# A change to a kernel

A Trainium2 kernel in raw Bass for eight cores. Each change is traced through the code before it is run; then its result is given, and at the end why.

## The inputs

From the reference program:

~~~python
kernel_name = 'mk_decoder_postln_d2_seqx_r4_b2f7f0'
~~~

The reference program's inputs, by name, type and shape, before any split over the cores:

~~~text
x: float32 [2, 1024, 256]
ctx_1024: float32 [2, 77, 256]
fside_1x16xSxS2_0: float32 [1, 16, 1024, 77]
mask_Bx1xSxS2_ik1: int32 [2, 1, 1024, 77]
L0_attn_gamma_h: float32 [256]
L0_attn_wq_h: float32 [256, 512]
L0_attn_wkv_h: float32 [256, 1024]
L0_attn_wo_h: float32 [512, 256]
L0_attn_ln_g: float32 [256]
L0_attn_ln_b: float32 [256]
L0_attn_wqkv_l: float32 [256, 1536]
L0_attn_wo_l: float32 [512, 256]
L0_attn_rt_q: float32 [256]
L0_attn_rt_kv: float32 [256]
L0_xattn_Wq: float32 [256, 256]
L0_xattn_bq: float32 [256]
L0_xattn_Wk: float32 [256, 256]
L0_xattn_bk: float32 [256]
L0_xattn_Wv: float32 [256, 256]
L0_xattn_bv: float32 [256]
L0_xattn_Wo: float32 [256, 256]
L0_ffn_fast_b: float32 [16, 16]
L0_ffn_w_fc: float32 [1024, 256]
L0_ffn_w_proj: float32 [256, 1024]
L0_ffn_u: float32 [1024, 16]
L0_ffn_v: float32 [16, 256]
L0_ffn_gate: float32 []
L1_attn_qkv_w: float32 [768, 256]
L1_attn_temperature: float32 [16, 1, 1]
L1_attn_proj_w: float32 [256, 256]
L1_attn_proj_b: float32 [256]
L1_xattn_w_out: float32 [256, 256]
L1_ffn_v_first: float32 [4, 512, 256]
L1_ffn_capital_shares: float32 [3]
L1_ffn_ln1_w: float32 [256]
L1_ffn_ln1_b: float32 [256]
L1_ffn_ln2_w: float32 [256]
L1_ffn_ln2_b: float32 [256]
L1_ffn_Wr: float32 [256, 256]
L1_ffn_Wv: float32 [256, 256]
L1_ffn_Wo: float32 [256, 256]
L1_ffn_Ws: float32 [256, 256]
L1_ffn_K_rwkv: float32 [2, 256, 1024]
L1_ffn_V_rwkv: float32 [2, 1024, 256]
L1_ffn_conf_rwkv: float32 [2, 256]
L1_ffn_W1: float32 [256, 256]
L1_ffn_W2: float32 [256, 256]
L1_ffn_W3: float32 [256, 256]
L1_ffn_conf_trans: float32 [256]
L1_ffn_w_diff: float32 [256]
L1_ffn_W_aff: float32 [256, 3]
L1_ffn_W_bridge: float32 [256, 256]
~~~

## The kernel

This version passes the check below. Parts that the changes do not touch are left out, as marked.

~~~python
from contextlib import ExitStack
import concourse.bass as bass
from concourse import mybir
F32 = mybir.dt.float32
FR = mybir.dt.float32r
BF16 = mybir.dt.bfloat16
I32 = mybir.dt.int32
ALU = mybir.AluOpType
ACT = mybir.ActivationFunctionType
AXX = mybir.AxisListType.X
P = 128
B, N, D = 2, 1024, 256
T = N // P
U = T // 2
DC = D // P
NC = 512
NH = N // NC
CORES = 8
CPB = CORES // B
NO = N // CPB
TO = NO // P
# ... lines 22 to 24 left out
PAIRS = H0 * DH // P
# ... lines 26 to 28 left out
WIN = 64
S2 = 77
HG = 4
HID = 1024
HT = HID // P
RANK = 16
LRK = 96
COMB = 6
ROWS = COMB * DK + 1
WP = PAIRS * (T + 2)
WD = WP // 2
LEAD = 3
# ... lines 41 to 46 stand in the diff
FIRST_CONSTS = 4
MASK_CONSTS = 6
CONSTS = 18
ONCE = 10
class Ring:
    def __init__(self, name, banks, full, free):
        self.name, self.banks, self.full, self.free = name, banks, full, free
    def bank(self, k):
        return self.banks[k % len(self.banks)]
def decoder(nc, a, out):
    ctx = ExitStack()
    with ctx:
# ... lines 59 to 62 left out
        X = sb("X", [T, D])
        with ExitStack() as space:
            OHT = space.enter_context(nc.sbuf_tensor("OHT", [P, NSEL // P, N], FR))
        XN = sb("XN", [T, D])
        XT = sb("XT", [2, DC, NP], FR)
        XO = sb("XO", [TO, D])
        XOT = sb("XOT", [DC, NO])
        quarter = sb("quarter", [U])
# ... lines 71 to 77 left out
        ident = sb("ident", [P])
        identb = sb("identb", [P], BF16)
        ones = sb("ones", [P])
# ... lines 81 to 128 left out
        W2P = overlay("W2P", 22016, [HT, D])
        W1P = overlay("W1P", 24064, [DC, HID])
        uW = overlay("uW", 18944, [HT, LRK])
# ... lines 132 to 134 left out
        SQ = overlay("SQ", 0, [NH, 2, HT, NC])
# ... lines 136 to 174 left out
        W2T, W1T = r(22016, HT, D), r(24064, DC, HID)
        sum1, sum2, sc1 = r(12288, HID), r(33280, D), r(12288, HID)
        above1, above2 = r(0, HID), r(26624, HT // 2, D)
        lr_v, lr_fb, lr_u = r(17408, D, parts=RANK), r(17664, RANK, parts=RANK), r(17920, HID, parts=RANK)
        lr_us, lr_z = r(21120, HT, RANK), r(21248, DC, RANK)
        sc1c, inv1c = r(21280, HT), r(21288, HT)
# ... lines 181 to 191 left out
        QS = R[:, 20480:20480 + 776 * 4].bitcast(BF16).rearrange("p (r s h c) -> p r s h c", r=2, s=2, h=H)
# ... lines 193 to 212 left out
        Vrw = r(24576, 2, HT, D)
# ... lines 214 to 218 left out
        He = r(0, 2, HT, NO)
        PS = ctx.enter_context(nc.psum_tensor("PS", [P, 8, 512], F32))
        bk = [PS[:, i, :] for i in range(8)]
        def ring(name, banks):
            return Ring(name, banks, sem(f"{name}_full"), sem(f"{name}_free"))
        A = ring("act_bank", [bk[i] for i in (0, 1, 2, 3)])
        V = ring("dve_bank", [bk[i] for i in (4, 5, 6, 7)])
        SR = ring("score_bank", [PS[:, i:i + 2, :] for i in (4, 6)])
        TR = ring("probT_bank", [bk[i] for i in (1, 2)])
        OR = ring("wout_bank", [bk[i] for i in (0, 3)])
        SS = ring("silu_bank", [PS[:, 2 * i:2 * i + 2, :] for i in range(3)])
        SO = ring("values_bank", [bk[6], bk[7]])
        S1 = ring("self_bank", [PS[:, 2 * i:2 * i + 2, :] for i in range(3)])
        O1 = ring("sout_bank", [bk[6]])
        R1 = ring("den_bank", [bk[7]])
# ... lines 234 to 253 left out
        qh_ready = sem("qh_ready")
# ... lines 255 to 261 left out
        ld_low = sem("ld_low")
# ... lines 263 to 272 left out
        xn_ready = sem("xn_ready")
# ... lines 274 to 279 left out
        e_norm = sem("e_norm")
# ... lines 281 to 302 left out
        ld_x = [sem(f"ld_x{u}") for u in range(U)]
        ld_bias = [sem("ld_bias0"), sem("ld_bias1")]
        marks = {}
# ... lines 306 to 314 left out
        class Eng:
# ... lines 316 to 322 left out
            def job(self, q):
                return self.n.get(q.name, 0)
            def bank(self, q):
                return q.bank(self.job(q) - 1)
            def take(self, q):
                self.n[q.name] = self.job(q) + 1
                return self.job(q)
            def claim(self, q):
                self.n[q.name] = self.job(q) + 1
                return self.job(q) > len(q.banks)
            def space(self, q):
                return self.job(q) - len(q.banks)
            def total(self, q, k=None):
                return self.job(q) if k is None else k
# ... lines 337 to 340 left out
            return v.unsqueeze(2).to_broadcast([P, H, n, DK])
        def heads(buf, i):
            return buf[:, D * i:D * i + D].rearrange("p (h d) -> p h d", h=H)
        @block.tensor
        def _(pe):
            mm = pe.matmul
            pe.wait_ge(const_ready, FIRST_CONSTS)
            g = Eng(pe)
            xn = [0]
            def accumulate(dst, pairs, first=True, last=True):
                for i, (lhsT, rhs) in enumerate(pairs):
                    ins = mm(dst, lhsT, rhs, start=(first and i == 0), stop=(last and i == len(pairs) - 1))
# ... lines 353 to 364 stand in the diff
                                           src[:, 2 * u + j, P * c:P * c + P], ident[:])
                ins.then_inc(q.full, 1)
# ... lines 367 to 376 stand in the diff
                ins.then_inc(A.full, 1)
            def xo(c, t):
                return XOT[:, c, P * t:P * t + P]
            def xt(i, c, t):
                return XT[:, i, c, PAD + P * t:PAD + P * t + P]
            def xh(i, c, n):
                return XT[:, i, c, PAD + NC * n:PAD + NC * n + NC]
            def project(w, rhs):
                return [pair for c in range(DC) for pair in split3(lambda i: w(i, c), lambda i: rhs(i, c))]
            def mark(name, q):
                marks.setdefault(name, []).append(g.job(q))
            def routes(k):
                for n in range(NH):
                    if g.claim(V):
                        pe.wait_ge(V.free, g.space(V))
                    accumulate(g.bank(V), [(rtb[:, k, c], xT0[:, c, NC * n:NC * n + NC]) for c in range(DC)]).then_inc(V.full, 1)
                mark("srow", V)
            def columns_of(k):
                pe.wait_ge(V.free, g.total(V, marks["srow"][k]))
                if g.claim(V):
                    pe.wait_ge(V.free, g.space(V))
                for t in range(T):
# ... lines 399 to 406 stand in the diff
            turn(2, XN, A)
            columns_of(0)
            turn(3, XN, A)
            for n in range(NH):
                pe.wait_ge(xt_ready, U // NH * (n + 1))
                for m in range(2 * PAIRS):
                    if n == 0 and m % PAIRS == 0:
                        if m:
                            routes(1)
                        pe.wait_ge(wqkv_split, m // PAIRS + 1)
                    if (n, m) == (1, 0):
                        columns_of(1)
# ... lines 419 to 429 left out
            mark("v1", V)
            banks = []
            for k in range(4):
# ... lines 433 to 435 left out
                banks.append(s)
            pe.wait_ge(xs_split, 1)
            for t in range(T):
                pe.wait_ge(oh_ready, (t + 1))
                for k in range(2):
                    for c in range(DC):
                        for i in range(2):
                            ins = mm(banks[2 * k + c][:, 0:NSEL], XS[:, i, t, P * c:P * c + P], OH[:, t % 4, k],
# ... lines 444 to 450 left out
                for h in range(2):
                    ins = pe.transpose(s[:, 256 * h + P * (t % 2):256 * h + P * (t % 2) + P],
                                       OH[:, t % 4, 0, P * h:P * h + P].bitcast(F32), ident[:])
                if t % 2 == 1:
                    ins.then_inc(A.full, 1)
                    mark("oh", A)
            pe.wait_ge(abs_sum, 2)
            for rhs in (sum1[:, 0:NC], sum1[:, NC:HID], sum2):
                if g.claim(A):
                    pe.wait_ge(A.free, g.space(A))
                mm(g.bank(A)[:, 0:rhs.shape[1]], ones[:], rhs, start=True, stop=True).then_inc(A.full, 1)
                mark("scale", A)
# ... lines 463 to 475 left out
            mark("hv", V)
# ... lines 477 to 479 left out
            def scores(k):
# ... lines 481 to 484 left out
                for j in range(2):
                    p = 2 * (k % 2) + j
                    if i >= T:
                        for e in range(2):
                            rows = slice(DH * e, DH * e + DH)
                            ins = mm(s[:, e, j], hqT[rows, p, P * (i - T):P * (i - T) + P], hk(p)[rows], start=True, stop=True)
                        continue
                    for w in range(2):
# ... lines 493 to 495 left out
                        for e in range(2):
                            rows = slice(DH * e, DH * e + DH)
                            ins = mm(s[WIN * w:WIN * w + WIN, e, j, lo:hi], qT[rows, p, q:q + WIN],
                                     kT[rows, p, P * i + lo:P * i + hi], start=True, stop=True)
                for w in range(2):
                    if k < 2:
                        blocks = [(0, 3 * WIN), (0,)][w]
                    else:
                        blocks = [(), (3 * WIN,) if i == T - 1 else ()][w]
                    for b in blocks:
                        for e in range(2):
                            ins = mm(s[WIN * w:WIN * w + WIN, e, :, b:b + WIN], identb[:, 0:WIN], unseen[:], start=True, stop=True)
# ... lines 508 to 517 stand in the diff
                                           E[:, i % 2, 2 * p + e, P * c:P * c + P], ident[:])
                ins.then_inc(TR.full, 1)
            def wout(k):
                i, p = k // PAIRS, k % PAIRS
                if p == 0:
                    if g.claim(OR):
                        pe.wait_ge(OR.free, g.space(OR))
                    wbank[0] = g.bank(OR)
                pe.wait_ge(TR.free, g.total(TR, k + 1))
                for c in range(2):
                    for e in range(2):
                        h = DH * (2 * p + e)
                        v = V1[:, i + c, h:h + DH] if i < T else hv[:, c, h:h + DH]
                        ins = mm(wbank[0][64 * e:64 * e + 64, P * p:P * p + P], v, PT[:, k % 3, 2 * e + c],
                                 start=(c == 0), stop=(c == 1))
                ins.then_inc(pt_used, 1)
            def project_context():
                pe.wait_ge(SR.free, WD)
                pe.wait_ge(ld_once, 16 * ONCE)
                pe.wait_ge(ld_ctx, 32)
                if g.claim(V):
                    pe.wait_ge(V.free, g.space(V))
                s = g.bank(V)
                for m in range(DC):
                    accumulate(s[:, P * m:P * m + S2], [(xw[:, 1, c, P * m:P * m + P], ctxT[:, c]) for c in range(DC)])
                accumulate(s[0:S2, 256:512], [(ctxT[:, c], xw[:, 2, c]) for c in range(DC)]).then_inc(V.full, 1)
            wbank = [None]
# ... lines 545 to 550 stand in the diff
                    continue
                for j in (2 * k, 2 * k + 1):
                    probs(j)
                    if j >= 1:
                        wout(j - 1)
            wout(WP - 1)
            pe.wait_ge(OR.free, g.total(OR))
            if g.claim(A):
                pe.wait_ge(A.free, g.space(A))
            s = g.bank(A)
            for h in range(2):
# ... lines 562 to 571 stand in the diff
                s = g.bank(V)
                for j in range(2):
                    t = 2 * u + j
                    accumulate(s[:, D * j:D * j + D],
                               [pair for p in range(PAIRS) for pair in split3(
                                   lambda i: (oTH, oTL)[i][:, p, P * t:P * t + P], lambda i: woP[:, i, p])], last=False)
                    if t == 0:
                        pe.wait_ge(A.free, g.total(A, marks["ho"][0]))
                    ins = accumulate(s[:, D * j:D * j + D],
                                     [(OHT[:, h, P * t:P * t + P], hoP[:, i, h]) for h in range(2) for i in range(2)], first=False)
# ... lines 582 to 608 stand in the diff
            for i in range(2):
                if g.claim(A):
                    pe.wait_ge(A.free, g.space(A))
                s = g.bank(A)
                for j in range(4):
                    ins = pe.transpose(s[0:LRK, P * j:P * j + P], uW[:, 4 * i + j].bitcast(F32), ident[:])
                ins.then_inc(A.full, 1)
            pe.wait_ge(kb_split, 1)
            slot = [None]
            def silu_scores(i):
                n = i // (2 * DC)
                units = []
                for k in (2 * i, 2 * i + 1):
                    if g.claim(SS):
                        pe.wait_ge(SS.free, g.space(SS))
                    units.append((g.bank(SS),) + pair_heads(k))
                for p, (w, q) in enumerate(((0, qH), (0, qL), (1, qH))):
                    for s, m, heads in units:
                        for e, j in enumerate(heads):
                            rows = slice(32 * (j // 2), 32 * (j // 2) + 32)
                            ins = mm(s[0:S2, e], kbP[rows, w, m, j], q[rows, m, NC * n:NC * n + NC], start=(p == 0), stop=(p == 2))
                        if p == 2:
                            ins.then_inc(SS.full, 1)
            def silu_out(i):
                if i % 2 == 0:
# ... lines 634 to 639 stand in the diff
                    for e, j in enumerate(heads):
                        c = 32 * (j // 2)
# ... lines 642 to 661 stand in the diff
                for j in range(2):
                    t = 2 * u + j
                    ins = accumulate(s[:, D * j:D * j + D], [(oTx[:, c, P * t:P * t + P], xw[:, 3, c]) for c in range(DC)])
# ... lines 665 to 680 stand in the diff
                    accumulate(s, [(W1P[:, c, P * m:P * m + P], xh(i, c, n)) for c in range(DC) for i in range(2)], last=False)
                    if m == 0:
                        pe.wait_ge(V.free, g.total(V, marks["z"][n]))
                    mm(s, uS[0:LRK, P * m:P * m + P], zS[0:LRK, NC * n:NC * n + NC], start=False, stop=True).then_inc(A.full, 1)
                    mark("relu", A)
            own_turned = []
            for u in range(U):
                if u == U - 1:
                    turn(0, X)
                if g.claim(V):
                    pe.wait_ge(V.free, g.space(V))
                s = g.bank(V)
                pe.wait_ge(sq_ready, (HT * (u // 2 + 1)))
                for j in range(2):
                    q = P * (2 * (u % 2) + j)
# ... lines 696 to 702 stand in the diff
                src = QS[:, i % 2, 1] if i < T else QS[:, i - T, 0]
                for hh in range(2):
                    if g.claim(A):
                        pe.wait_ge(A.free, g.space(A))
                    s = g.bank(A).bitcast(BF16)
                    for h in range(8):
                        ins = pe.transpose(s[0:ROWS, P * h:P * h + P], src[:, 8 * hh + h], identb[:])
                    ins.then_inc(A.full, 1)
                mark("split", A)
            def project_kv(t):
                pe.wait_ge(V.free, g.total(V, marks["turn"][t // 2 - U]))
                if g.claim(V):
                    pe.wait_ge(V.free, g.space(V))
                accumulate(g.bank(V), project(lambda i, c: xt(i, c, t), lambda i, c: wkv1P[:, i, c])).then_inc(V.full, 1)
                mark("qk", V)
            def project_q():
# ... lines 719 to 727 left out
                mark("qk", V)
            for t in range(T + TO + 2):
                if t < T:
                    project_kv(t)
                if t == T - 2:
                    pe.wait_ge(own_ready, 1)
                    turn_own(XO)
                    own_turned.append(g.job(A))
# ... lines 736 to 742 left out
            def self_scores(k):
# ... lines 744 to 747 left out
                for j in range(4):
                    h = 4 * hg + j
                    ins = mm(s[:, j], KT[0:ROWS, h, P * kt:P * kt + P], QT[0:ROWS, h], start=True, stop=True)
                ins.then_inc(S1.full, 1)
            def self_out(k):
                hg, kt = units[k]
                if kt == 0:
                    if g.claim(O1):
                        pe.wait_ge(O1.free, g.space(O1))
                    slot[0] = g.bank(O1)
                pe.wait_ge(S1.free, g.total(S1, k + 1))
                for j in range(4):
                    ins = mm(slot[0][32 * j:32 * j + 32, 0:NO], V32[:, kt, 4 * hg + j], Pb[:, k % 4, j],
# ... lines 761 to 763 left out
                mark("pb", S1)
            def spread(i):
# ... lines 766 to 768 left out
                mm(g.bank(R1)[:, 0:NO], selden[:], OS, start=True, stop=True).then_inc(R1.full, 1)
# ... lines 770 to 777 left out
            self_scores(1)
            for k in range(len(units)):
                if k + 2 < len(units):
                    self_scores(k + 2)
                self_out(k)
                if k % T == 2 and k > T:
                    spread(k // T - 1)
            assert len(units) % len(S1.banks) == 2
            g.claim(PJ)
            pe.wait_ge(S1.free, len(units) - 2)
            project_groups(0, 1)
            spread(HG - 1)
# ... lines 790 to 797 stand in the diff
            def cross_scores(t):
                for m in range(DC):
                    for hh in range(2):
                        if g.claim(V):
                            pe.wait_ge(V.free, g.space(V))
                        s = g.bank(V)
                        mm(s[:, 0:4 * S2], xo(m, t), kblk1[:, m, 4 * hh:4 * hh + 4].rearrange("p h k -> p (h k)"),
                           start=True, stop=True).then_inc(V.full, 1)
            def cross_probs(t, half):
                pe.wait_ge(sc_exp, 2 * t + half + 1)
                for i in (2 * half, 2 * half + 1):
                    if g.claim(A):
                        pe.wait_ge(A.free, g.space(A))
                    s = g.bank(A)
                    for h in range(4):
                        ins = pe.transpose(s[0:S2, P * h:P * h + P], SC[:, t, 4 * i + h], ident[:])
                    ins.then_inc(A.full, 1)
                mark("cp", A)
            def cross_values(t):
# ... lines 817 to 819 left out
                for h in range(H):
                    if h % 8 == 0:
                        pe.wait_ge(A.free, g.total(A, marks["cp"][2 * t + h // 8]))
                    m, j = h // 8, 32 * ((h % 8) // 2)
                    ins = mm(s[j:j + 32, P * m:P * m + P], vpad1[:, h], PTx[:, t, h], start=(h % 2 == 0), stop=(h % 2 == 1))
                ins.then_inc(V.full, 1)
                mark("ov", V)
            def turn_sums(t):
# ... lines 828 to 831 left out
                for c in range(DC):
                    ins = pe.transpose(s[:, P * c:P * c + P], RX[:, t, 8 * c:8 * c + 8].rearrange("p h d -> p (h d)"), ident[:])
                ins.then_inc(A.full, 1)
                mark("rt1", A)
# ... lines 836 to 840 left out
            cross_values(0)
            turn_sums(0)
            cross_probs(1, 1)
            cross_values(1)
            turn_sums(1)
            pe.wait_ge(ld_wout, 16)
            if g.claim(V):
                pe.wait_ge(V.free, g.space(V))
            s = g.bank(V)
            for j in range(TO):
                pe.wait_ge(V.free, g.total(V, marks["ov"][j]))
                ins = accumulate(s[:, D * j:D * j + D], [(oT1[:, c, P * j:P * j + P], w_out[:, c]) for c in range(DC)])
# ... lines 853 to 872 stand in the diff
                pe.wait_ge(A.free, g.space(A))
            state = g.bank(A)
            accumulate(state[:, 0:NO], [(w7[:, Ws, c, 0:P], own(c)) for c in range(DC)])
            pe.wait_ge(V.free, g.total(V))
            if g.claim(V):
                pe.wait_ge(V.free, g.space(V))
            s = g.bank(V)
            for j in range(TO):
                ins = accumulate(s[:, D * j:D * j + D], [(G[:, c, P * j:P * j + P], w7[:, Wo, c]) for c in range(DC)])
            ins.then_inc(V.full, 1)
            accumulate(state[:, NO:2 * NO], [(w7[:, Ws, c, P:2 * P], own(c)) for c in range(DC)]).then_inc(A.full, 1)
            mark("st", A)
# ... lines 885 to 899 stand in the diff
                    ins.then_inc(A.full, 1)
                    mark("expert_relu", A)
            if g.claim(V):
                pe.wait_ge(V.free, g.space(V))
            s = g.bank(V)
            for t in range(TO):
                ins = accumulate(s[:, 8 * t:8 * t + 7], [(xo(c, t), gatew[:, c, 0:7]) for c in range(DC)])
            ins.then_inc(V.full, 1)
            wide(V, W1, own)
            for x in range(2):
                pe.wait_ge(sq_ready, NH * HT + HT // 2 * (x + 1))
                if g.claim(V):
                    pe.wait_ge(V.free, g.space(V))
                s = g.bank(V)
                for j in range(TO):
                    ins = accumulate(s[:, D * j:D * j + D], [(He[:, x, k, P * j:P * j + P], Vrw[:, x, k]) for k in range(HT)])
                ins.then_inc(V.full, 1)
            mark("expert", V)
# ... lines 918 to 924 left out
            mark("end", V)
# ... lines 926 to 928 left out
        def _(sp):
            g = Eng(sp)
            for u in range(U):
                sp.dma_start(X[:, 2 * u:2 * u + 2], a["x"][256 * u:256 * u + 256, :].rearrange("(t p) d -> p t d", p=P)).then_inc(ld_x[u], 16)
# ... lines 933 to 938 left out
            for dst, src in (
# ... lines 940 to 949 left out
            ):
                sp.dma_start(dst, src).then_inc(ld_once, 16)
# ... lines 952 to 954 left out
            for dst, src in ((lr_v, a["v"]), (lr_u, a["uT"]), (lr_fb, a["fbT"])):
                sp.dma_start(dst, src).then_inc(ld_low, 16)
            sp.wait_ge(V.full, g.total(V, marks["l0"][0]))
            sp.dma_start(maskI, a["maskT"]).then_inc(ld_mask, 16)
            sp.wait_ge(SO.full, NH * DC)
# ... lines 960 to 976 left out
            sp.wait_ge(xn_ready, 4 * U + 5)
            sp.dma_start(out.rearrange("(t p) d -> p t d", p=P), XO[:]).then_inc(st_out, 16)
            sp.wait_ge(st_out, 16)
        @block.gpsimd
        def _(pool):
# ... lines 982 to 989 left out
            seq(pool.memset(ones[:], 1.0))
            seq(pool.memset(nhalf[:], -0.5))
            seq(pool.memset(ident[:], 0.0))
            sel(ident[:], ALU.not_equal, 1.0, 0, [[-1, P]], 1)
# ... lines 994 to 996 left out
            def rstd_unit(u=None, n=2):
                k = norm[0]
                norm[0] += 1
                u = k % U if u is None else u
                pool.wait_ge(ve_ready, (k + 1))
                pool.tensor_tensor(rstd[:, 2 * u:2 * u + n], ve[:, 2 * u:2 * u + n], nhalf[:, 0:n], ALU.pow).then_inc(rstd_ready, 1)
            for u in range(U):
# ... lines 1004 to 1031 left out
            pool.wait_ge(V.full, g.total(V, marks["srow"][1]))
# ... lines 1033 to 1039 left out
            for k in range(WD):
                pool.wait_ge(rs_ready, (k + 1))
                i, h = k // 2, 4 * (k % 2)
                pool.tensor_tensor(E[:, i % 2, h:h + 4], E[:, i % 2, h:h + 4],
                                         rs[:, i % 2, h:h + 4].unsqueeze(2).to_broadcast([P, 4, KEYS]), ALU.mult).then_inc(e_norm, 1)
                if k == 2:
                    pool.wait_ge(ld_wheavy, 64)
                    pool.wait_ge(V.full, g.total(V, marks["hv"][0]))
# ... lines 1048 to 1062 left out
            pool.wait_ge(TR.full, g.total(TR, WP))
# ... lines 1064 to 1066 left out
            for u in range(U):
# ... lines 1068 to 1071 left out
            for u in range(U):
                rstd_unit()
            pool.wait_ge(SO.full, NH * DC)
            pool.memset(projp, 0.0).then_inc(projp_zero, 1)
            pool.wait_ge(ld_wqkv1, 16)
            pool.wait_ge(A.full, g.total(A, marks["relu"][-1]))
# ... lines 1078 to 1081 left out
            for u in range(U):
# ... lines 1083 to 1093 left out
            pool.wait_ge(A.full, g.total(A, marks["split"][0]))
# ... lines 1095 to 1109 left out
            pool.tensor_tensor(XO[:], XO[:], XP, ALU.add).then_inc(x2_ready, 1)
            rstd_unit(0)
            assert norm[0] == 4 * U + 4, norm[0]
        @block.scalar
        def _(act):
# ... lines 1115 to 1131 left out
            def evac_T(u):
                k = turned[0]
                turned[0] += 1
                job = marks["turn"][U + k]
                act.wait_ge(V.full, job)
                act.activation(XT[:, 0, :, PAD + 256 * u:PAD + 256 * u + 256],
                               V.bank(job - 1).rearrange("p (c n) -> p c n", c=DC), ACT.Copy).then_inc(xth_ready, 1)
            def square(t):
                act.activation(junkq[:, t], X[:, t], ACT.Square, accum_out=ss0[:, t:t + 1]).then_inc(ss_ready, 1)
            def route_rows(k):
                if k:
                    act.wait_ge(V.free, g.total(V, marks["scol"][0]))
                for n in range(NH):
                    job = marks["srow"][k] - NH + 1 + n
                    act.wait_ge(V.full, job)
                    act.activation(Srow[:, k, NC * n:NC * n + NC], V.bank(job - 1), ACT.Copy).then_inc(V.free, 1)
# ... lines 1148 to 1152 left out
            for k in range(2):
                for c in range(DC):
                    ins = act.activation(rtb[:, k, c], ones[:], ACT.Copy, scale=cols[:, 14 + 2 * k + c:15 + 2 * k + c])
# ... lines 1156 to 1164 left out
            for u in range(U):
                act.wait_ge(ld_x[u], 16)
            act.wait_ge(const_ready, MASK_CONSTS)
            for n in range(NH):
# ... lines 1169 to 1179 left out
                if n == 0:
                    act.wait_ge(rn0_ready, 1)
                    for t in range(T):
                        act.activation(XS[:, 0, t], X[:, t], ACT.Copy, scale=rn0[:, t:t + 1]).then_inc(xs_high, 1)
            act.wait_ge(V.free, g.total(V, marks["scol"][1]))
            for t in range(T + 1):
                job = marks["scol"][1] + 1 + t
                act.wait_ge(V.full, job)
                act.activation(V1[:, t], V.bank(job - 1), ACT.Copy).then_inc(V.free, 1)
            act.wait_ge(V.full, g.total(V, marks["v1"][0]))
# ... lines 1190 to 1193 left out
            for u in range(U):
# ... lines 1195 to 1198 left out
            for _ in range(3):
# ... lines 1200 to 1230 left out
            for k in range(-LEAD, WD + 1):
                if k + LEAD < WD:
                    window_exp(k + LEAD)
# ... lines 1234 to 1241 left out
            for n in range(NH):
                for m in range(DC):
                    if n == 0 and m == DC - 1:
                        evac_T(2)
                        evac_T(3)
                    job = marks["q"][DC * n + m]
                    act.wait_ge(V.full, job)
                    act.activation(qH[:, m, NC * n:NC * n + NC], V.bank(job - 1), ACT.Identity,
                                   bias=cols[:, 6 + m:7 + m]).then_inc(qh_ready, 1)
            for i in range(2):
                act.wait_ge(A.full, g.take(A))
                act.activation(uS[0:LRK, 4 * P * i:4 * P * i + 4 * P], g.bank(A)[0:LRK], ACT.Copy).then_inc(A.free, 1)
            for k in range(SILU_UNITS):
                act.wait_ge(SS.full, g.take(SS))
# ... lines 1256 to 1269 stand in the diff
                        act.wait_ge(sq_ready, k - 3)
                    act.activation(hr[:, k % 4], g.bank(A), ACT.Relu, scale=sc1c[:, m:m + 1]).then_inc(A.free, 1)
                    act.wait_ge(A.free, g.total(A))
                    act.activation(SQ[:, n, 0, m], hr[:, k % 4], ACT.Square).then_inc(sqh_ready, 1)
            for u in range(U):
                evac_T(u)
            def squares(t):
                act.wait_ge(V.full, g.total(V, marks["qk"][t]))
                s = V.bank(marks["qk"][t] - 1)
                for w in range(1 if t < T else TO):
                    k = t + w
                    if k >= 2:
# ... lines 1282 to 1329 left out
            for x in range(2):
                for i in range(HT // 2):
# ... lines 1332 to 1336 left out
        def _(dve):
# ... lines 1338 to 1343 left out
            def stats(u, q=None, of=X, to=None, scale=None, again=False):
# ... lines 1345 to 1369 left out
            def normalise(u, dst, src=X):
                unit[0] += 1
                dve.wait_ge(rstd_ready, (unit[0]))
                for t in (2 * u, 2 * u + 1):
                    ins = ts(dst[:, t], src[:, t], mv[:, t, 0:1], rstd[:, t:t + 1], ALU.subtract, ALU.mult)
                ins.then_inc(xn_ready, 1)
            def normalise_both():
                unit[0] += 1
                dve.wait_ge(rstd_ready, unit[0])
                for dst, k in ((XN, 2), (XO, 0)):
                    for t in range(TO):
                        ins = ts(dst[:, t], XO[:, t], mv[:, t, 0:1], rstd[:, k + t:k + t + 1], ALU.subtract, ALU.mult)
                    ins.then_inc(xn_ready, 1)
            def scale_turned(u):
                dve.wait_ge(A.full, g.total(A, marks["turn"][u]))
                if u >= 2:
                    dve.wait_ge(xt_ready, u - 1)
                s = A.bank(marks["turn"][u] - 1).rearrange("p (c n) -> p c n", c=DC)
# ... lines 1388 to 1401 left out
            def norm_all(dst, q=None, loaded=False, before=None, after=None, scale=None):
                for u in range(U):
# ... lines 1404 to 1407 left out
                    if q is not None and u == U - 1:
                        split_T(0)
                    stats(u, q, scale=scale)
                    if q is not None and u == U - 1:
# ... lines 1412 to 1414 left out
                normalise(U - 1, dst)
# ... lines 1416 to 1420 left out
            for u in range(U):
                dve.wait_ge(ld_x[u], 16)
                stats(u)
                if u >= 1:
                    normalise(u - 1, XN)
            dve.wait_ge(ld_routes, 32)
            scale_turned(0)
            normalise(U - 1, XN)
            for u in range(1, U):
                low_scaled(u - 1)
                scale_turned(u)
            low_scaled(U - 1)
# ... lines 1433 to 1440 left out
            for k in range(2):
                for n in range(NH):
                    g.take(V)
                dve.wait_ge(V.full, g.take(V))
                if k:
                    dve.wait_ge(V.free, g.job(V) - 1)
# ... lines 1447 to 1459 left out
            for t in range(T):
                ins = stt(XS[:, 1, t], X[:, t], rn0[:, t:t + 1], XS[:, 0, t].bitcast(F32), ALU.mult, ALU.subtract)
# ... lines 1462 to 1468 left out
            for t in range(T):
                if t >= 4:
                    dve.wait_ge(A.full, g.total(A, marks["oh"][t // 2 - 2]))
# ... lines 1472 to 1489 left out
            for i, job in enumerate(marks["scale"]):
                dve.wait_ge(A.full, g.total(A, job))
                dve.wait_ge(A.free, g.total(A, job - 1))
                if i < NH:
                    ts(sc1[:, NC * i:NC * i + NC], A.bank(job - 1), 1.0 / D, 1e-5, ALU.mult, ALU.max).then_inc(A.free, 1)
                else:
                    ts(sc2[:], A.bank(job - 1)[:, 0:D], 1.0 / HID, 1e-5, ALU.mult, ALU.max).then_inc(A.free, 1)
            dve.wait_ge(A.free, g.total(A, marks["scale"][-1]))
            for c in range(DC):
                if c:
                    dve.wait_ge(ternary_ready, c)
                ternary(W1P[:, c], W1T[:, c], sc1, above1)
# ... lines 1502 to 1514 left out
            for k in range(-LEAD, WD):
                if k + LEAD < WD:
                    window_max(k + LEAD)
# ... lines 1518 to 1523 left out
                if 0 < k + LEAD <= WD:
                    window_sum(k + LEAD - 1)
# ... lines 1526 to 1542 left out
            s = A.bank(marks["ho"][0] - 1).rearrange("p (s d) -> p s d", s=2)
            tt(hoP[:, 1], s, hoP[:, 0].bitcast(F32), ALU.subtract).then_inc(A.free, 1)
            for h in range(2):
                if h:
                    dve.wait_ge(ternary_ready, 2 + h)
                rows = slice(HT // 2 * h, HT // 2 * h + HT // 2)
                ternary(W2P[:, rows], W2T[:, rows], sc2[:].unsqueeze(1).to_broadcast([P, HT // 2, D]), above2)
            def low_rank():
                job = marks["lr"][0]
                dve.wait_ge(lr_zero, 2)
                dve.wait_ge(A.full, g.total(A, job))
                s = A.bank(job - 1)
                done(dve.tensor_copy(sc1c, s[:, 0:HT]))
                done(dve.reciprocal(inv1c, sc1c))
                done(tt(lr_us, s[:, RANK:RANK * (HT + 1)].rearrange("p (m k) -> p m k", m=HT),
                        inv1c.unsqueeze(2).to_broadcast([P, HT, RANK]), ALU.mult))
                done(ts(lr_z, s[:, 160:160 + DC * RANK].rearrange("p (c k) -> p c k", c=DC), cols[:, 12:13], None, ALU.mult))
                high = uW[:, :, 0:64].rearrange("p m (b k) -> p m b k", b=2)[:, :, :, 0:RANK]
                done(dve.tensor_copy(high, lr_us.unsqueeze(2).to_broadcast([P, HT, 2, RANK])))
                tt(uW[:, :, 64:64 + RANK], lr_us, uW[:, :, 0:RANK].bitcast(F32), ALU.subtract).then_inc(us_ready, 1)
                zv = [zW[:, i].rearrange("p c (b k) -> p c b k", b=3)[:, :, :, 0:RANK] for i in range(2)]
                z = lr_z.unsqueeze(2).to_broadcast([P, DC, 3, RANK])
                dve.tensor_copy(zv[0], z).then_inc(A.free, 1)
                dve.wait_ge(A.free, g.total(A, job))
                tt(zv[1], z, zv[0].bitcast(F32), ALU.subtract).then_inc(lr_ready, 1)
            def z_low(n):
# ... lines 1569 to 1571 left out
                tt(zS[32:32 + RANK, cut], g.bank(V)[32:32 + RANK], zS[32:32 + RANK, cut].bitcast(F32), ALU.subtract).then_inc(V.free, 1)
# ... lines 1573 to 1580 left out
            norm_all(X, V, after=between_turns)
# ... lines 1582 to 1586 left out
            dve.wait_ge(mask_ready, 1)
            def heads_out(i):
                n, m = i // DC, i % DC
                dve.wait_ge(SO.full, g.take(SO))
                dve.tensor_copy(oTx[:, m, NC * n:NC * n + NC], g.bank(SO)).then_inc(SO.free, 1)
            for k in range(SILU_UNITS):
                n = k // (4 * DC)
                dve.wait_ge(SS.free, k + 1)
                tt(at(k), at(k), maskN[:, NC * n:NC * n + NC].unsqueeze(1).to_broadcast([S2, 2, NC]), ALU.mult).then_inc(masked, 1)
                if k % 4 == 3 and k > 4:
                    heads_out(k // 4 - 1)
            heads_out(NH * DC - 1)
# ... lines 1599 to 1605 stand in the diff
                dve.wait_ge(dve_step, g.steps())
                dve.wait_ge(sqh_ready, k + 1)
                tt(SQ[:, n, 1, m], sqf[:, k % 2], SQ[:, n, 0, m].bitcast(F32), ALU.subtract).then_inc(sq_ready, 1)
            norm_all(X, V, scale=sc2)
            for u in range(U):
                own_rows, rows = XO[:].rearrange("p t d -> p (t d)"), X[:, 2 * u:2 * u + 2].rearrange("p t d -> p (t d)")
                if u == 0:
                    ins = ts(own_rows, rows, quarter[:, 0:1], None, ALU.mult)
                else:
                    ins = stt(own_rows, rows, quarter[:, u:u + 1], own_rows, ALU.mult, ALU.add)
                if u < U - 1:
                    ins.then_inc(dve_step, g.step())
# ... lines 1618 to 1624 left out
            for t in range(T + 1):
# ... lines 1626 to 1628 left out
                if t < T:
                    if t >= 2:
                        dve.wait_ge(A.full, g.total(A, marks["split"][t - 2]))
# ... lines 1632 to 1661 left out
            stats(0, PJ, XO)
            normalise(0, XO, XO)
# ... lines 1664 to 1678 left out
            def cross_out(t):
                dve.wait_ge(V.full, g.take(V))
                dve.wait_ge(A.free, g.total(A, marks["rt1"][t]))
# ... lines 1682 to 1692 left out
            stats(0, V, XO, again=True)
            normalise_both()
            dve.wait_ge(xn_ready, 4 * U + 3)
            dve.wait_ge(A.free, g.total(A, marks["sg"][0]))
            dve.wait_ge(V.full, g.take(V))
            tt(G, g.bank(V).rearrange("p (m n) -> p m n", m=DC), SG, ALU.mult).then_inc(V.free, 1)
            stats(0, V, XO, XP)
            normalise(0, XN, XP)
# ... lines 1701 to 1726 left out
            for x in range(2):
                for i in range(HT // 2):
                    dve.wait_ge(A.free, g.total(A, marks["expert_relu"][HT // 2 * x + i]))
# ... lines 1730 to 1733 left out
            dve.wait_ge(A.free, g.total(A, marks["ss2"][0]))
# ... lines 1735 to 1737 left out
            for x in range(3):
# ... lines 1739 to 1742 left out
                else:
                    dve.wait_ge(V.free, g.total(V, g.job(V) - 1))
                for t in range(TO):
                    ins = stt(XO[:, t], s[:, t], cc[:, t, x:x + 1], XO[:, t], ALU.mult, ALU.add)
                ins.then_inc(V.free, 1)
            dve.wait_ge(V.free, g.total(V))
            stats(0, None, XO)
            normalise(0, XO, XO)
def kernel(**inputs):
# ... lines 1752 to 1759 left out
    shared = {
# ... lines 1761 to 1772 left out
        "capital": a("L1_ffn_capital_shares"), "Wr": a("L1_ffn_Wr"), "Wv": a("L1_ffn_Wv"),
# ... lines 1774 to 1778 left out
    for core in range(CORES):
        e, quarter = core // CPB, core % CPB
        own = slice(NO * quarter, NO * quarter + NO)
        laid = dict(shared)
        laid.update({
            "x": a("x")[e], "xT": a("x")[e].T, "ctx": a("ctx_1024")[e], "ctxT": a("ctx_1024")[e].T,
            "maskT": a("mask_Bx1xSxS2_ik1")[e, 0].T, "fside": a("fside_1x16xSxS2_0")[0, :, own],
# ... lines 1786 to 1795 left out
~~~

## The check

Each version is built for the chip and then run in the instruction-level simulator with its race detector on. The run must end, and the outputs must be finite and agree with the reference within bounds. A version can fail by a data race, a semaphore race, a deadlock, NaN or inf, wrong values, a read of memory that it has not written, or a refusal by the build. The simulator fills memory that was never written with NaN and refuses most reads of bytes that still belong to an earlier tile.

## Change 1, to the kernel above

~~~diff
--- before.py
+++ after.py
@@ -41,6 +41,7 @@
 SILU_PAIRS = ((0, 2), (4, 6), (1, 3), (5, 7))
 SILU_UNITS = NH * DC * 4
 AT_SLOTS = 6
+Z_AT = 5
 EXPERT = ("Wr", "Wv", "Wo", "Ws", "W1", "W2", "W3")
 NEG = -1.0e30
 EPS = 1.0e-5
@@ -353,12 +354,16 @@
                 return ins
             def split3(wide, moving):
                 return [(wide(0), moving(0)), (wide(0), moving(1)), (wide(1), moving(0))]
-            def turn(u, src, q=V):
+            def spin(n, s):
+                for _ in range(n):
+                    mm(s[:, 0:P], ones[:], ident[:], start=True, stop=True)
+            def turn(u, src, q=V, spins=0):
                 xn[0] += 1
-                pe.wait_ge(xn_ready, xn[0])
                 if g.claim(q):
                     pe.wait_ge(q.free, g.space(q))
                 s = g.bank(q)
+                spin(spins, s)
+                pe.wait_ge(xn_ready, xn[0])
                 for c in range(DC):
                     for j in range(2):
                         ins = pe.transpose(s[:, 256 * c + P * j:256 * c + P * j + P],
@@ -367,10 +372,13 @@
                 mark("turn", q)
             def await_turned():
                 pe.wait_ge(V.free, g.total(V, marks["turn"][-1]))
-            def turn_own(src):
+            def turn_own(src, ready=0, spins=0):
                 if g.claim(A):
                     pe.wait_ge(A.free, g.space(A))
                 s = g.bank(A)
+                if ready:
+                    spin(spins, s)
+                    pe.wait_ge(xn_ready, ready)
                 for c in range(DC):
                     for j in range(TO):
                         ins = pe.transpose(s[:, NO * c + P * j:NO * c + P * j + P], src[:, j, P * c:P * c + P], ident[:])
@@ -399,8 +407,9 @@
                     ins = pe.transpose(g.bank(V)[:, t:t + 1], Srow[0:1, k, P * t:P * t + P], ident[0:1, 0:1])
                 ins.then_inc(V.full, 1)
                 mark("scol", V)
-            turn(0, XN, A)
-            turn(1, XN, A)
+            turn(0, XN, A, spins=9)
+            turn(1, XN, A, spins=2)
+            spin(4, bk[4])
             pe.wait_ge(rtb_ready, 1)
             pe.wait_ge(ld_xT, 16)
             routes(0)
@@ -508,10 +517,12 @@
                 ins.then_inc(SR.full, 1)
             def probs(k):
                 i, p = k // PAIRS, k % PAIRS
-                pe.wait_ge(e_norm, k // 2 + 1)
                 if g.claim(TR):
                     pe.wait_ge(TR.free, g.space(TR))
                 s = g.bank(TR)
+                if k == WP - 4:
+                    spin(9, s)
+                pe.wait_ge(e_norm, k // 2 + 1)
                 for e in range(2):
                     for c in range(2):
                         ins = pe.transpose(s[:, P * (2 * e + c):P * (2 * e + c) + P],
@@ -545,6 +556,8 @@
             for k in range(-LEAD, WD):
                 if k == WD - 1:
                     project_context()
+                if k + LEAD == 2:
+                    spin(7, bk[3])
                 if k + LEAD < WD:
                     scores(k + LEAD)
                 if k < 0:
@@ -562,10 +575,23 @@
                 ins = accumulate(s[:, D * h:D * h + D], [(hqT[:, p, P * h:P * h + P], wo_h[:, p]) for p in range(PAIRS)])
             ins.then_inc(A.full, 1)
             mark("ho", A)
+            def low_rank_columns():
+                pe.wait_ge(ld_low, 48)
+                if g.claim(A):
+                    pe.wait_ge(A.free, g.space(A))
+                s = g.bank(A)
+                for m in range(HT):
+                    pe.transpose(s[:, m:m + 1], sc1[0:1, P * m:P * m + P], ident[0:1, 0:1])
+                    pe.transpose(s[:, RANK * (m + 1):RANK * (m + 2)], lr_u[:, P * m:P * m + P], ident[0:RANK, 0:RANK])
+                for c in range(DC):
+                    ins = mm(s[:, 160 + RANK * c:160 + RANK * (c + 1)], lr_v[:, P * c:P * c + P], lr_fb, start=True, stop=True)
+                ins.then_inc(A.full, 1)
+                mark("lr", A)
             pe.wait_ge(ot_low, T)
             pe.wait_ge(wo_split, PAIRS)
             for u in range(U):
                 if u == U - 1:
+                    low_rank_columns()
                     turn(0, X)
                 if g.claim(V):
                     pe.wait_ge(V.free, g.space(V))
@@ -582,27 +608,21 @@
                 ins.then_inc(V.full, 1)
             mark("l0", V)
             turn(1, X)
-            pe.wait_ge(ld_low, 48)
-            if g.claim(A):
-                pe.wait_ge(A.free, g.space(A))
-            s = g.bank(A)
-            for m in range(HT):
-                pe.transpose(s[:, m:m + 1], sc1[0:1, P * m:P * m + P], ident[0:1, 0:1])
-                pe.transpose(s[:, RANK * (m + 1):RANK * (m + 2)], lr_u[:, P * m:P * m + P], ident[0:RANK, 0:RANK])
-            for c in range(DC):
-                ins = mm(s[:, 160 + RANK * c:160 + RANK * (c + 1)], lr_v[:, P * c:P * c + P], lr_fb, start=True, stop=True)
-            ins.then_inc(A.full, 1)
-            mark("lr", A)
             pe.wait_ge(xw0_split, 1)
             for n in range(NH):
-                await_turned()
                 for m in range(DC):
                     if n == 0 and m == DC - 1:
                         turn(2, X)
                         turn(3, X)
+                    if m == 0:
+                        turns = g.job(V)
                     if g.claim(V):
                         pe.wait_ge(V.free, g.space(V))
                     s = g.bank(V)
+                    if n == 0 and m == 0:
+                        spin(8, s)
+                    if m == 0:
+                        pe.wait_ge(V.free, turns)
                     accumulate(s, project(lambda i, c: xw0[:, i, c, P * m:P * m + P], lambda i, c: xh(i, c, n))).then_inc(V.full, 1)
                     mark("q", V)
             pe.wait_ge(us_ready, 1)
@@ -634,6 +654,10 @@
                     if g.claim(SO):
                         pe.wait_ge(SO.free, g.space(SO))
                     slot[0] = g.bank(SO)
+                    if i == SILU_UNITS // 2 - 2:
+                        spin(6, slot[0])
+                if i == SILU_UNITS // 2 - 1:
+                    spin(3, SS.bank(2 * i - 1)[:, 0])
                 pe.wait_ge(masked, 2 * i + 2)
                 for k in (2 * i, 2 * i + 1):
                     m, heads = pair_heads(k)
@@ -642,20 +666,25 @@
                         ins = mm(slot[0][c:c + 32, :], vpad0[:, 8 * m + j], at(k)[:, e], start=(j % 2 == 0), stop=(j % 2 == 1))
                 if i % 2 == 1:
                     ins.then_inc(SO.full, 1)
+            pe.wait_ge(V.free, g.total(V, marks["q"][DC - 1]))
+            spin(3, V.bank(g.job(V)))
             pe.wait_ge(A.free, g.total(A))
-            pe.wait_ge(V.free, g.total(V, marks["q"][DC - 1]))
             for i in range(SILU_UNITS // 2 + 2):
                 if i == 1:
                     pe.wait_ge(V.free, g.total(V))
+                    spin(5, SO.banks[0])
+                if i == 2:
+                    spin(4, SO.banks[1])
                 if i < SILU_UNITS // 2:
                     silu_scores(i)
                 if i >= 2:
                     silu_out(i - 2)
             pe.wait_ge(SS.free, g.total(SS))
+            spin(3, SS.banks[0][:, 0])
             pe.wait_ge(SO.free, g.total(SO))
             for u in range(U):
                 if u == U - 1:
-                    turn(0, X)
+                    turn(0, X, spins=3)
                 if g.claim(V):
                     pe.wait_ge(V.free, g.space(V))
                 s = g.bank(V)
@@ -665,16 +694,22 @@
                 ins.then_inc(V.full, 1)
             turn(1, X)
             pe.wait_ge(ternary_ready, 4)
-            for n in range(NH):
-                await_turned()
+            def low_rank_product(n):
                 if g.claim(V):
                     pe.wait_ge(V.free, g.space(V))
+                if n == 0:
+                    spin(8, g.bank(V))
+                await_turned()
                 accumulate(g.bank(V)[0:LRK], project(lambda i, c: zW[:, i, c], lambda i, c: xh(i, c, n))).then_inc(V.full, 1)
                 mark("z", V)
+            low_rank_product(0)
+            for n in range(NH):
                 for m in range(HT):
                     if n == 0 and m == 2:
                         turn(2, X)
                         turn(3, X)
+                    if n == 0 and m == Z_AT:
+                        low_rank_product(1)
                     if g.claim(A):
                         pe.wait_ge(A.free, g.space(A))
                     s = g.bank(A)
@@ -696,7 +731,7 @@
                     ins = accumulate(s[:, D * j:D * j + D], [(SQ[:, u // 2, i, k, q:q + P], W2P[:, k]) for k in range(HT) for i in range(2)])
                 ins.then_inc(V.full, 1)
             for u in range(1, U):
-                turn(u, X)
+                turn(u, X, spins=12 if u == 2 else 0)
             pe.wait_ge(wkv1_split, 2)
             def split_T(i):
                 pe.wait_ge(qs_ready, (i + 1))
@@ -790,8 +825,7 @@
             project_groups(1, HG - 1)
             project_groups(HG - 1, HG)
             pe.wait_ge(S1.free, g.total(S1))
-            pe.wait_ge(xn_ready, 4 * U + 1)
-            turn_own(XO)
+            turn_own(XO, ready=4 * U + 1, spins=14)
             pe.wait_ge(A.free, g.total(A))
             pe.wait_ge(PJ.free, g.total(PJ))
             pe.wait_ge(kv1_ready, 2 + DC)
@@ -853,20 +887,22 @@
             ins.then_inc(V.full, 1)
             mark("cross", V)
             Wr, Wv, Wo, Ws, W1, W2, W3 = range(7)
-            def wide(q, w, src):
+            def wide(q, w, src, spins=0):
+                turned_own = g.job(A)
                 if g.claim(q):
                     pe.wait_ge(q.free, g.space(q))
                 s = g.bank(q)
+                if spins:
+                    spin(spins, s)
+                    pe.wait_ge(A.free, turned_own)
                 for m in range(DC):
                     ins = accumulate(s[:, NO * m:NO * m + NO], [(w7[:, w, c, P * m:P * m + P], src(c)) for c in range(DC)])
                 ins.then_inc(q.full, 1)
             def own(c):
                 return XOT[:, c]
-            pe.wait_ge(xn_ready, 4 * U + 2)
-            turn_own(XN)
+            turn_own(XN, ready=4 * U + 2, spins=15)
             pe.wait_ge(ld_w7, 16 * 7)
-            pe.wait_ge(A.free, g.total(A))
-            wide(A, Wr, own)
+            wide(A, Wr, own, spins=4)
             mark("sg", A)
             wide(V, Wv, own)
             if g.claim(A):
@@ -885,15 +921,17 @@
             pe.wait_ge(A.free, g.total(A, marks["st"][0]))
             wide(A, W2, lambda c: ST[:, c])
             mark("ss2", A)
-            pe.wait_ge(xn_ready, 4 * U + 4)
-            turn_own(XN)
-            pe.wait_ge(A.free, g.total(A))
+            turn_own(XN, ready=4 * U + 4, spins=2)
+            turned_own = g.job(A)
             pe.wait_ge(ld_exp, 64)
             for x in range(2):
                 for i in range(HT // 2):
                     if g.claim(A):
                         pe.wait_ge(A.free, g.space(A))
                     s = g.bank(A)
+                    if (x, i) == (0, 0):
+                        spin(4, s)
+                        pe.wait_ge(A.free, turned_own)
                     for j in range(2):
                         m = 2 * i + j
                         ins = accumulate(s[:, NO * j:NO * j + NO], [(Krw[:, x, c, P * m:P * m + P], own(c)) for c in range(DC)])
@@ -1256,14 +1294,18 @@
                 act.activation(at(k), g.bank(SS)[0:S2], ACT.Silu, scale=DK ** -0.5).then_inc(SS.free, 1)
             evac_T(0)
             evac_T(1)
-            for n in range(NH):
+            def z_evac(n):
                 job = marks["z"][n]
                 act.wait_ge(V.full, job)
                 act.activation(zS[0:LRK, NC * n:NC * n + NC], V.bank(job - 1)[0:LRK], ACT.Copy).then_inc(z_high, 1)
+            z_evac(0)
+            for n in range(NH):
                 for m in range(HT):
                     if n == 0 and m == 2:
                         evac_T(2)
                         evac_T(3)
+                    if n == 0 and m == Z_AT:
+                        z_evac(1)
                     act.wait_ge(A.full, g.take(A))
                     k = HT * n + m
                     if k >= 4:
@@ -1599,7 +1641,7 @@
             norm_all(X, V, after=lambda: z_low(0))
             for k in range(NH * HT):
                 n, m = k // HT, k % HT
-                if k == HT:
+                if k == Z_AT:
                     z_low(1)
                 dve.wait_ge(A.free, g.total(A, marks["relu"][k]))
                 tt(sqf[:, k % 2], hr[:, k % 4], hr[:, k % 4], ALU.mult).then_inc(dve_step, g.step())
~~~

### Trace

1. The diff in order:
   - Constant `Z_AT = 5`.
   - New `spin(n, s)`: matmuls of `ones` by `ident` into 128 columns of a bank. `turn` and `turn_own` move the `xn_ready` wait behind the claim and optional spins.
   - Spins in `turn(0/1, XN, A)`, then in `bk[4]`.
   - `probs`: `e_norm` wait after the TR claim, 9 spins at `k == WP - 4`.
   - 7 spins in `bk[3]` before `scores(2)`.
   - `low_rank_columns` moves ahead of `turn(0, X)` (ring A, `ld_low`).
   - q loop: `await_turned` becomes `turns = g.job(V)`, spins, wait.
   - Silu part: spins in SO, SS and V banks; two waits swap.
   - `turn(0, X, spins=3)`; `low_rank_product(1)` moves to n = 0, m = 5, with ACT `z_evac` and DVE `z_low` to match; a later turn gets 12 spins.
   - `turn_own` calls take `ready`; `wide` and the expert loop spin, then wait for the turned tile.

2. Spin operands. `mm(s[:, 0:P], ones[:], ident[:], start=True, stop=True)` is fp32, 128 by 128 by 128, output in one bank. The scale sums already use `ones[:]` as the fp32 stationary operand. Is it written? PE first waits `const_ready, FIRST_CONSTS` = 4; pool's visible sequence is ones, nhalf, the `ident` memset and the `ident` select, which is four. The results are finite. Every later group in these banks opens with `start=True` or a transpose, and per the Trainium skill's PSUM page MATMULs start and complete in program order, so spun values are overwritten, never added to.

3. `turn`: does spinning before `xn_ready` touch a bank still being read? The order is `claim`, `wait_ge(q.free, space)`, `spin`, then `xn_ready`. The first A jobs have fresh banks 0 to 3; a fifth job waits for free >= 1. The source tile is read only by the transposes, after the wait. `spin(4, bk[4])` comes before `routes(0)`, the first V job, so bank 4 is fresh. These close.

4. `spin(7, bk[3])` at `k + LEAD == 2`, k = -1, after `scores(0)` and `scores(1)`. Scores use banks 4 to 7; TR is 1 and 2; OR is 0 and 3, and no `probs` has run. Can an A job in bank 3 still be unread? A jobs visible before: turns, the q/k projections, `oh`, then three `scale` jobs; lines 463 to 475 and 477 to 479 are left out. Each claimed A job waits for the job four earlier, and the plain attention code itself takes banks 0 to 3 for TR and OR without a first claim, so it depends on A being drained. Whether that drain is an explicit wait before `scores`, or arrives later through `e_norm`, lies in the left-out lines. No printed line shows an unread bank 3. It remains an open risk.

5. `probs`: spin follows `g.claim(TR)` and its free wait, so the bank is free. The delayed `e_norm` wait still precedes the transposes of E, and both waits stood ahead of these transposes before the change too. No cycle arises.

6. `low_rank_columns`. A order was ho, lr; it is still ho, lr, as the turns between use V. Does `ld_low` depend on something later? SP issues its three `ld_low` DMAs before `wait_ge(V.full, marks["l0"][0])`, so that later wait does not gate them; lines 952 to 954 are not visible. `sc1` was written before its A.free increments, which PE has long passed. `low_rank()` on DVE keeps its program place, and its wait on `A.full` for lr is merely met sooner.

7. q loop. At n = 0, m = 0, `turns = g.job(V)` is turn 1's job, the old value. At n = 1 it is q1's job, later than turn 3: stricter. ACT evacuates turns 2 and 3 and q1 before q2, so the stricter wait asks nothing of q2 and no cycle shows in the printed code.

8. Silu spins. The last V jobs are q3 = J, q2 = J-1, q1 = J-2, turn 3 = J-3. `V.bank(g.job(V))` is the bank of J+1, thus of J-3. The preceding wait is V.free >= marks q[1] = J-2, so turn 3 is freed. At i = 1 `V.free` total precedes SO.banks[0]; at i = 2 bank 7 is still without an SO job. In `silu_out(6)` the spin follows the SO claim. In `silu_out(7)`, `SS.bank(13)` is index 1; jobs on it are 1, 4, 7, 10, 13. Was 13 freed? `silu_out(6)` waited `masked >= 14`, and DVE raises the 14th only after `SS.free >= 14`. Closed by `dve.wait_ge(SS.free, k + 1)`. The open SO group sits in another bank, so the zero region of a spin's start does not reach it. The last SS spin follows `SS.free` total.

9. `low_rank_product`. V order: turn 0, turn 1, z0, turn 2, turn 3, z1, as before. PE at m = 5 waits for turn 3's free, then issues z1. ACT does relu 0 to 4, `z_evac(1)`, relu 5. DVE does k = 0 to 4, `z_low(1)`, k = 5. Relu 4 needs sq_ready >= 1 (DVE k = 0); DVE k = 4 needs square 4, ahead of `z_evac(1)`; relu 5 needs sq_ready >= 2, already due from k = 1. No cycle. Both halves of `zS` use separate columns `NC * n`, and the n = 1 product still waits `marks["z"][1]`, appended at n = 0. A.full ordering is untouched, since z lives in V.

10. `turn_own(XO, ready=4 * U + 1, spins=14)` spins before DVE has read PJ. Does PJ share an A bank? 32 units modulo three S1 banks is 2, matching the assert; the wait `S1.free >= 30` frees only index 2, banks 4 and 5, for the first `project_groups`. So PJ lies there, outside A's banks 0 to 3, and `S1.free` total is waited before the spin.

11. `wide(A, Wr, own, spins=4)`: `turned_own` is taken before the claim, so it is the own-turn job, equal to the removed total. The expert loop takes it likewise and waits at (0, 0) before the first `own(c)` read. `w7` and `ld_exp` waits stay.

12. Forecast: nothing certain fails. The riskiest new access is the `bk[3]` spin, not fully closed by printed lines; among those closed, the SS.bank(13) spin rests on `masked >= 14`. If anything fails, an unordered bank 3 access is met first; a pass is the likelier result.

Verdict before the run: it passes the check (chance of passing: 79 in 100).

### Result

The version passed the check. It also gave the right result on a Trainium2 chip.

## Why change 1 passed

A near version failed with a data race:

~~~text
PsumBankConflict: PSUM bank conflict (core 0): Activation READ(PS) and the earlier PE WRITE(PS) both use PSUM bank 4, partitions 0-31, and nothing orders them: the earlier instruction is PE instruction #1023 and engine Activation is only synchronized with PE instructions through #1006.
Prior Instruction I-1327 :  PE Matmult out=[dt.float32@PS_set+2048:[[4096, 128], [1, 128]]] in=[dt.float32@ident_set:[[128, 128], [1, 128]], dt.float32@ones_set:[[128, 128], [1, 128]]] start_tensor_calc=True stop_tensor_calc=True tile_size=(128, 128) tile_position=(0, 0) 
[cut]
~~~

From that version to this one:

~~~diff
--- before.py
+++ after.py
@@ -668,5 +668,5 @@
                     ins.then_inc(SO.full, 1)
             pe.wait_ge(V.free, g.total(V, marks["q"][DC - 1]))
-            spin(3, V.bank(marks["q"][0] - 1))
+            spin(3, V.bank(g.job(V)))
             pe.wait_ge(A.free, g.total(A))
             for i in range(SILU_UNITS // 2 + 2):
~~~

The easiest place to break is the spin in a V bank right after the q projections. Call the last V job J. The loop gives q0 = J-5, turn 2 = J-4, turn 3 = J-3, q1 = J-2, q2 = J-1, q3 = J. Job j uses `banks[(j - 1) % 4]`.

`pe.wait_ge(V.free, g.total(V, marks["q"][DC - 1]))` waits for J-2 frees, so q2 and q3 may still be unread. `V.bank(g.job(V))` is the bank of the next job, last used by turn 3, which is freed.

The near version wrote `V.bank(marks["q"][0] - 1)`, the bank of q0. It is also q2's, four jobs later, and no line there waits for q2's free. The message shows a PE matmult of `ident` and `ones`, a spin, at element 2048, bank 4, with a later Activation read that nothing orders. The printed text cuts off the read's instruction, but the numbers fit the `qH` evacuation of q2: the six matmuls of q3, the eight `uW` transposes and the three spins make 17, which is #1023 less #1006. Activation was thus ordered only as far as q2's last matmul, whose `V.full` that evacuation waits for.

The rule, from the message and from the Trainium skill's PSUM page: two engines may not touch one bank and quadrant unordered. Of the other spins, those in `turn(0, XN, A, spins=9)`, `turn(1, XN, A, spins=2)` and `spin(4, bk[4])` write banks that no job has used yet, and the one in `SS.bank(13)` rests on `masked >= 14`. The rest follow a claim's free wait or an explicit one where the lines are printed; for `bk[3]` the result shows no conflict.

The trace in hindsight. The forecast was right. Step 8 decided it: it numbered q3 = J down to turn 3 = J-3, saw that the wait reaches only J-2, and put the spin in turn 3's bank. Recounted, this holds, as do `SS.bank(13)` (13 % 3 = 1, units 1, 4, 7, 10, 13 counted from 0) and `masked >= 14`.

Step 2's count of four constants, step 4's drain of bank 3 and step 10's place of `PJ` rested partly on left-out lines. The pass settles these for the simulator's checks: no conflict was reported on bank 3. The chip run gave the right result as well. Step 12 ranked bank 3 as the riskiest, whereas the near failure lay at the V-bank spin.

To carry over. When filler matmuls are put into a ring bank between jobs, number the last jobs of the ring, find which job last used the chosen bank, and check that the wait just before covers that job's free.
